# A change to a kernel

A Trainium2 kernel in Tile for eight cores. Each change is traced through the code before it is run; then its result is given, and at the end why.

## The inputs

From the reference program:

~~~python
kernel_name = 'mk_macaron_d1_jaxref_r4_c7fbf4'
~~~

The reference program's inputs, by name, type and shape, before any split over the cores:

~~~text
L0_attn_hidden_states: bfloat16 [8, 512, 256]
L0_attn_Wq: bfloat16 [256, 256]
L0_attn_bq: bfloat16 [256]
L0_attn_Wk: bfloat16 [256, 256]
L0_attn_bk: bfloat16 [256]
L0_attn_Wv: bfloat16 [256, 256]
L0_attn_bv: bfloat16 [256]
L0_ffn_gamma1: bfloat16 [256]
L0_ffn_Wq: bfloat16 [256, 256]
L0_ffn_bq: bfloat16 [256]
L0_ffn_Wdown: bfloat16 [256, 64]
L0_ffn_bdown: bfloat16 [64]
L0_ffn_Wup: bfloat16 [64, 512]
L0_ffn_bup: bfloat16 [512]
L0_ffn_Wo: bfloat16 [256, 256]
L0_ffn_bo: bfloat16 [256]
L0_ffn_gamma2: bfloat16 [256]
L0_ffn_Wg: bfloat16 [256, 8]
L0_ffn_bg: bfloat16 [8]
L0_ffn_We: bfloat16 [8, 256, 256]
~~~

## The kernel

This version passes the check below.

~~~python
import random
import contextlib
import ml_dtypes
import numpy as np
from concourse import bass, mybir
BF = mybir.dt.bfloat16
F32 = mybir.dt.float32
ALU = mybir.AluOpType
AF = mybir.ActivationFunctionType
AX = mybir.AxisListType
def input_shard_spec():
    return {"L0_attn_hidden_states": (("core_a", "core_b", "hbm"), None, None)}
def kernel(tc, ins, outs):
    nc = tc.nc
    out = outs[0]
    x_in = ins["L0_attn_hidden_states"]
    pe, dve, act, pool, sp = nc.tensor, nc.vector, nc.scalar, nc.gpsimd, nc.sync
    bf = ml_dtypes.bfloat16
    part = np.arange(128)
    par = np.stack([(part // 32) % 2 == q for q in range(2)], 1)
    cst = np.concatenate([np.eye(128), -np.eye(128), par], 1).astype(bf)
    cst_d = nc.inline_tensor(cst, "c_cst")
    col = np.arange(512)
    mask_a = np.stack([((part // 16) % 2 == r) for r in range(2)])
    mask_b = np.stack([np.where((col // 16) % 2 == r, 0.0, -1e30) for r in range(2)])
    mask_d = nc.inline_tensor(np.concatenate([mask_a, mask_b], 1).astype(bf), "c_mask")
    RC = (1 + 1e-6) ** -0.5
    B1, B2, B3, B4 = (1.5, 6, 1.5, 3)
    OPT = (0, 1, 1, 1, 1)
    NZ = (0, 0.0)
    PMASK = [(0, 0, 0, 0, 0, 0, 0, 0), (0, 1, 0, 1, 0, 1, 0, 1), (0, 1, 1, 1, 0, 1, 1, 1), (1, 1, 1, 1, 1, 1, 1, 1)][OPT[1]]
    HBENG = [["dve", "dve"], ["dve", "act"], ["act", "act"]][OPT[4]]
    OENG = [{"pool": 0.65}, {"dve": 0.335}][OPT[2]]
    class Bank:
        def __init__(self):
            self.left, self.slot = 0, None
        def f(self, shape=(512,)):
            t = banks[self.slot]
            return t[:] if len(shape) == 1 else t[:].rearrange(
                "p (a b) -> p a b" if len(shape) == 2 else "p (a b c) -> p a b c", **dict(zip("abc", shape)))
        def h(self):
            return bbanks[self.slot][:]
    class Task:
        __slots__ = ("engs", "fn", "deps", "kids", "acq", "uses", "tail", "n", "ready", "end", "eng", "idx", "spare", "nmm", "bias", "prio", "start", "w", "cols", "kw")
    tasks, writer, readers = [], {}, {}
    bias = [0.0]
    release = {}
    def op(engs, fn, r=(), w=(), spare=0, nmm=1, cols=0, kw=1.0):
        t = Task()
        t.engs, t.fn, t.kids, t.n, t.ready, t.idx, t.spare = engs, fn, [], 0, 0.0, len(tasks), spare
        t.nmm, t.bias, t.w, t.cols, t.kw = nmm, bias[0], w, cols, kw
        deps = {}
        for k in r:
            if k in writer:
                deps[writer[k]] = 1
            t.ready = max(t.ready, release.get(k, 0.0)) if not isinstance(k, Bank) else t.ready
        for k in w:
            if k in writer:
                deps[writer[k]] = 1
            for d in readers.get(k, ()):
                deps[d] = 1
        t.deps = list(deps)
        t.uses = {k for k in list(r) + list(w) if isinstance(k, Bank)}
        t.acq = [k for k in t.uses if k.left == 0]
        for k in t.uses:
            k.left += 1
        for k in r:
            readers.setdefault(k, []).append(t)
        for k in w:
            writer[k] = t
            readers[k] = []
        for d in t.deps:
            d.kids.append(t)
        tasks.append(t)
        return t
    def lat(a, b):
        return 0.19 if a != b else (0.02 if a == "pe" else 0.13)
    def run():
        rng = random.Random(NZ[0])
        for t in reversed(tasks):
            c = min(t.engs.values())
            t.tail = c + max([0.19 + k.tail for k in t.kids], default=0.0)
            t.prio = t.tail + t.bias + (rng.gauss(0.0, NZ[1]) if NZ[1] else 0.0)
        names = ["pe", "dve", "act", "pool"]
        free = dict.fromkeys(names, 0.0)
        slots = [(0.0, k) for k in range(8)]
        pend = {t: len(t.deps) for t in tasks}
        avail = [t for t in tasks if not t.deps]
        now, order, done = 0.0, [], 0
        tick, seen, warm = 1.64, 0.0, 0
        slot, block = 62, 0.0
        def at(t, e):
            return max([t.ready] + [d.end + lat(d.eng, e) for d in t.deps])
        while done < len(tasks):
            nxt, hit = [], False
            nfree = sum(1 for f, _ in slots if f <= now)
            for e in names:
                if free[e] > now:
                    nxt.append(free[e])
                    continue
                best = None
                for t in avail:
                    if e not in t.engs:
                        continue
                    a = at(t, e)
                    if a > now:
                        nxt.append(a)
                        continue
                    if t.acq and nfree < len(t.acq) + t.spare:
                        continue
                    mine = now + t.engs[e]
                    if any(max(free[o], at(t, o), now) + c < mine - 1e-9 for o, c in t.engs.items() if o != e):
                        nxt.extend(max(free[o], at(t, o)) for o in t.engs if o != e)
                        continue
                    if best is None or t.prio > best.prio:
                        best = t
                if best is None:
                    continue
                t = best
                hit = True
                t.eng, t.end = e, now + t.engs[e]
                t.start = now
                if e == "pe":
                    while now >= tick:
                        warm = (warm + 1) if seen >= 3060 else 0
                        tick, seen = tick + 3.4133, 0.0
                    seen += t.cols * t.kw
                    if t.cols:
                        t.end = now + t.engs[e] - t.cols / 1200 + t.cols / (1200 if not warm else 2400 if warm == 1 else 1950)
                        free[e] = t.end
                    for _ in range(2 * t.nmm):
                        slot += 1
                        if slot % 256 == 0:
                            here = now + t.engs[e] * _ / (2 * t.nmm)
                            wait = max(0.0, block + 3.65 - here)
                            block = here + wait
                            t.end += wait
                    free[e] = t.end
                free[e] = t.end
                avail.remove(t)
                done += 1
                slots.sort()
                for b in t.acq:
                    b.slot = slots.pop(0)[1]
                nfree -= len(t.acq)
                for b in t.uses:
                    b.left -= 1
                    if b.left == 0:
                        slots.append((t.end + 0.2, b.slot))
                order.append(t)
                for k in t.kids:
                    pend[k] -= 1
                    if pend[k] == 0:
                        avail.append(k)
                        nxt.append(at(k, e))
            if not hit:
                nxt.extend(f for f, _ in slots)
                now = min(x for x in nxt if x > now)
        with tc.manual_schedule():
            for t in order:
                t.fn(t.eng)
    with contextlib.ExitStack() as stack:
        cp = stack.enter_context(tc.sbuf_pool(name="const", bufs=1))
        x0 = cp.tile([128, 4, 256], BF, name="x0")
        xv = x_in.rearrange("o (i p) d -> p (o i) d", p=128)
        act.dma_start(out=x0[:, 0, :], in_=xv[:, 0, :])
        def wload(name, shape, src, eng):
            t = cp.tile(shape, BF, name=name)
            eng.dma_start(out=t[:], in_=src)
            return t
        I = lambda n: ins["L0_" + n]
        row = lambda n: I(n).rearrange("(o n) -> o n", o=1)
        chunk = lambda n: I(n).rearrange("(c p) n -> p c n", p=128)
        colv = lambda n: I(n).rearrange("(c p) -> p c", p=128)
        cst_t = wload("cst", [128, 258], cst_d[:, :], sp)
        ident, nident, mkb = cst_t[:, 0:128], cst_t[:, 128:256], cst_t[:, 256:258]
        act.dma_start(out=x0[:, 1:4, :], in_=xv[:, 1:4, :])
        act.preload_act_table_set("natural_log_exp_and_others")
        g1b = wload("g1b", [128, 2], colv("ffn_gamma1"), sp)
        Wd = wload("Wd", [128, 2, 64], chunk("ffn_Wdown"), sp)
        Wq = wload("Wq", [128, 2, 256], chunk("ffn_Wq"), pool)
        bd = wload("bd", [64, 1], I("ffn_bdown").rearrange("(p o) -> p o", o=1), pool)
        Wu = cp.tile([65, 512], BF, name="Wu")
        sp.dma_start(out=Wu[0:64], in_=I("ffn_Wup")[:, :])
        sp.dma_start(out=Wu[64:65], in_=row("ffn_bup"))
        bq = wload("bq", [1, 256], row("ffn_bq"), sp)
        msk = wload("msk", [2, 640], mask_d[:, :], sp)
        mA, mB = msk[:, 0:128], msk[:, 128:640]
        bo = cp.tile([128, 256], BF, name="bo")
        pool.dma_start(out=bo[:], in_=row("ffn_bo").to_broadcast([128, 256]))
        Wo = wload("Wo", [128, 2, 256], chunk("ffn_Wo"), sp)
        g2b = wload("g2b", [128, 2], colv("ffn_gamma2"), sp)
        Wg = wload("Wg", [128, 2, 8], chunk("ffn_Wg"), sp)
        bgB = cp.tile([128, 8], BF, name="bgB")
        sp.dma_start(out=bgB[:], in_=row("ffn_bg").to_broadcast([128, 8]))
        We = cp.tile([128, 8, 2, 256], BF, name="We")
        for e in range(8):
            sp.dma_start(out=We[:, e], in_=I("ffn_We")[e].rearrange("(c p) n -> p c n", p=128))
        aWq = wload("aWq", [128, 2, 256], chunk("attn_Wq"), sp)
        aWk = wload("aWk", [128, 2, 256], chunk("attn_Wk"), sp)
        aWv = wload("aWv", [128, 2, 256], chunk("attn_Wv"), sp)
        abq = wload("abq", [128, 2], colv("attn_bq"), sp)
        abk = wload("abk", [128, 2], colv("attn_bk"), sp)
        abv = wload("abv", [1, 256], row("attn_bv"), sp)
        ones = cp.tile([128, 128], BF, name="ones")
        dve.memset(ones[:], 1.0)
        eps_t = cp.tile([128, 3], F32, name="eps")
        epss = {}
        for k, v in enumerate((RC * RC * 1e-11, 1e-5, 256e-6)):
            dve.memset(eps_t[:, k:k + 1], v)
            epss[v] = eps_t[:, k:k + 1]
        hdTs, VTs, qps = [], [], []
        for s in range(4):
            t = cp.tile([65, 128], BF, name=f"hdT{s}")
            dve.memset(t[64:65, :], 1.0)
            hdTs.append(t)
            t = cp.tile([128, 8, 32, 2], BF, name=f"qp{s}")
            dve.memset(t[:, :, 16:32, :], 0.0)
            qps.append(t)
        for s in range(4):
            t = cp.tile([128, 16, 48], BF, name=f"VT{s}")
            pool.memset(t[:, :, 32:48], 1.0)
            VTs.append(t)
        pp = stack.enter_context(tc.psum_pool(name="ps", bufs=1))
        banks = [pp.tile([128, 512], F32, name=f"bank{k}") for k in range(8)]
        bbanks = [b[:].bitcast(BF) for b in banks]
        def f32(name, src, key, at, eng="dve"):
            t = cp.tile(list(src.shape), F32, name=name)
            release[key + "b"] = at
            op({eng: 0.1}, lambda e: (dve if e == "dve" else pool).tensor_copy(out=t[:], in_=src), [key + "b"], [key])
            return t
        release.update({("x0", 0): 2.3, ("x0", 1): 3.4, ("x0", 2): 3.4, ("x0", 3): 3.4, "cst": 3.0, "Wdb": 4.3, "Wqb": 4.6, "Wu": 5.8,
                        "bq": 6.5, "msk": 7.2, "bo": 6.5, "Wo": 8.0, "Wgb": 9.5, "bgB": 9.5, "Web": 16.0, "aW": 18.5})
        g1 = f32("g1", g1b[:], "g1", 3.6)
        for c in range(2):
            op({"dve": 0.1}, lambda e, c=c: dve.tensor_scalar(out=Wd[:, c, :], in0=Wd[:, c, :], scalar1=g1[:, c:c + 1], scalar2=RC, op0=ALU.mult, op1=ALU.mult), ["g1", "Wdb"], ["Wd" + "01"[c]])
        for c in range(2):
            op({"dve": 0.15}, lambda e, c=c: dve.tensor_scalar(out=Wq[:, c, :], in0=Wq[:, c, :], scalar1=g1[:, c:c + 1], scalar2=RC, op0=ALU.mult, op1=ALU.mult), ["g1", "Wqb"], ["Wq" + "01"[c]])
        bdf = f32("bdf", bd[:], "bdf", 5.2)
        g2 = f32("g2", g2b[:], "g2", 9.0, "pool")
        for c in range(2):
            op({"pool": 0.15}, lambda e, c=c: pool.tensor_scalar(out=Wg[:, c, :], in0=Wg[:, c, :], scalar1=g2[:, c:c + 1], scalar2=16.0, op0=ALU.mult, op1=ALU.mult), ["g2", "Wgb"], ["Wg" + "01"[c]])
        for ex in range(8):
            for c in range(2):
                op({"pool": 0.53}, lambda e, ex=ex, c=c: pool.tensor_scalar(out=We[:, ex, c, :], in0=We[:, ex, c, :], scalar1=g2[:, c:c + 1], scalar2=0.0, op0=ALU.mult, op1=ALU.add), ["g2", "Web"], [("We", ex, c)])
        mk = f32("mk", mkb, "mk", 3.2, "pool")
        abqf = f32("abqf", abq[:], "abqf", 19.5, "pool")
        abkf = f32("abkf", abk[:], "abkf", 19.5, "pool")
        mbq = cp.tile([128, 2, 2], F32, name="mbq")
        for c in range(2):
            op({"pool": 0.2}, lambda e, c=c: pool.tensor_tensor(out=mbq[:, :, c], in0=mk[:], in1=abqf[:, c:c + 1].to_broadcast([128, 2]), op=ALU.mult), ["mk", "abqf"], [("mbq", c)])
        def wide(t):
            v = t[:]
            while len(v.shape) > 2:
                v = v.rearrange("p a b c -> p (a b c)" if len(v.shape) == 4 else "p a b -> p (a b)")
            return v.bitcast(mybir.dt.uint32)
        E_ = {"dve": dve, "act": act, "pool": pool}
        def copy(e, out, in_):
            (act.copy if e == "act" else E_[e].tensor_copy)(out=out, in_=in_)
        def scale(e, out, in_, s):
            if e == "act":
                act.activation(out=out, in_=in_, func=AF.Copy, scale=s)
            else:
                E_[e].tensor_scalar(out=out, in0=in_, scalar1=s, scalar2=None, op0=ALU.mult)
        tiles = {}
        def T(name, i, shape, dt=BF):
            if (name, i) not in tiles:
                tiles[name, i] = cp.tile(shape, dt, name=f"{name}_{i}")
            return tiles[name, i]
        def stats(xt, kx, i):
            st, mv = T("st", i, [128, 6], F32), T("mv", i, [128, 2], F32)
            op({"dve": 0.335}, lambda e: dve.bn_stats(out=st[:], in_=xt[:, i, :]), [kx], [("st", i)])
            op({"dve": 0.075}, lambda e: dve.bn_aggr(out=mv[:], in_=st[:]), [("st", i)], [("mv", i)])
            return mv
        def rsqrt(i, name, src, ksrc, eps):
            t, r = T(name + "l", i, [128, 1], F32), T(name, i, [128, 1], F32)
            op({"act": 0.19}, lambda e: act.activation(out=t[:], in_=src, func=AF.Ln, bias=epss[eps]), [ksrc], [(name + "l", i)])
            op({"act": 0.1}, lambda e: act.activation(out=r[:], in_=t[:], func=AF.Exp, scale=-0.5), [(name + "l", i)], [(name, i)])
            return r
        def norm(xt, kx, i, mv, r, kr, hb, eng):
            if eng == "dve":
                op({"dve": 0.32}, lambda e: dve.tensor_scalar(out=hb[:], in0=xt[:, i, :], scalar1=mv[:, 0:1], scalar2=r[:], op0=ALU.subtract, op1=ALU.mult), [kx, ("mv", i), kr], [("hb", i)])
            else:
                nb = T("nb", i, [128, 1], F32)
                op({"dve": 0.07}, lambda e: dve.scalar_tensor_tensor(out=nb[:], in0=mv[:, 0:1], scalar=-1.0, in1=r[:], op0=ALU.mult, op1=ALU.mult), [("mv", i), kr], [("nb", i)])
                op({"act": 0.4}, lambda e: act.activation(out=hb[:], in_=xt[:, i, :], func=AF.Identity, scale=r[:], bias=nb[:]), [kx, ("nb", i), kr], [("hb", i)])
        def transpose_in(hb, khb, i, name):
            hT = T(name, i, [128, 2, 128])
            ps = Bank()
            def tr(e):
                for c in range(2):
                    pe.transpose(ps.h()[:, 128 * c:128 * c + 128], hb[:, 128 * c:128 * c + 128], ident)
            op({"pe": 0.215}, tr, [khb, "cst"], [ps], nmm=2, cols=256, kw=1.0)
            op({"act": 0.28, "dve": 0.2}, lambda e: copy(e, hT[:].rearrange("p c n -> p (c n)"), ps.h()[:, 0:256]), [ps], [(name, i)])
            return hT
        def ffn(xt, nx, xo, no, i):
            kx = (nx, i)
            K = lambda n: (n, i)
            W = lambda name, shape, dt=BF: T(name, i, shape, dt)
            hdT, VT, qp = hdTs[i], VTs[i], qps[i]
            mv = stats(xt, kx, i)
            rsc = rsqrt(i, "rsc", mv[:, 1:2], K("mv"), RC * RC * 1e-11)
            hb = W("hb", [128, 256])
            norm(xt, kx, i, mv, rsc, K("rsc"), hb, HBENG[0])
            hT = transpose_in(hb, K("hb"), i, "hT")
            pd, pq, pk = Bank(), Bank(), Bank()
            def f_hd(e):
                for c in range(2):
                    pe.matmul(pd.f()[0:64, 0:128], lhsT=Wd[:, c, :], rhs=hT[:, c, :], start=c == 0, stop=c == 1)
            op({"pe": 0.22}, f_hd, [K("hT"), "Wd0", "Wd1"], [pd], nmm=2, cols=256, kw=1.0)
            op({"act": 0.25}, lambda e: act.activation(out=hdT[0:64, :], in_=pd.f()[0:64, 0:128], func=AF.Identity, bias=bdf[:, 0:1]), [pd, "bdf"], [K("hdT")])
            def f_q(e):
                for c in range(2):
                    pe.matmul(pq.f()[:, 0:256], lhsT=hT[:, c, :], rhs=Wq[:, c, :], start=False, stop=c == 1)
            op({"pe": 0.2}, lambda e: pe.matmul(pq.f()[:, 0:256], lhsT=ones[0:1, :], rhs=bq[0:1, :], start=True, stop=False), ["bq", K("hb")], [pq], cols=256, kw=0.01)
            op({"pe": 0.43}, f_q, [K("hT"), "Wq0", "Wq1"], [pq], nmm=2, cols=512, kw=1.0)
            op({"act": 0.28, "dve": 0.335}, lambda e: copy(e, qp[:, :, 0:16, :].rearrange("p y d q -> p y q d"), pq.f((16, 2, 16))[:, 0:8]), [pq], [K("qp")])
            op({"pe": 0.43}, lambda e: pe.matmul(pk.f(), lhsT=hdT[:], rhs=Wu[:], start=True, stop=True), [K("hdT"), "Wu"], [pk], cols=512, kw=0.5)
            kv = W("kv", [128, 8, 32, 2])
            op({"act": 0.48, "dve": 0.6}, lambda e: copy(e, kv[:].rearrange("p y d q -> p y q d"), pk.f((8, 2, 32))), [pk], [K("kv")])
            qT, kvT = W("qT", [128, 32, 16]), W("kvT", [128, 32, 16])
            op({"dve": 0.33}, lambda e: dve.transpose(out=wide(qT).rearrange("p (t y) -> p y t", y=8), in_=wide(qp).rearrange("p (y d) -> p y d", d=32)), [K("qp")], [K("qT")])
            op({"dve": 0.33}, lambda e: dve.transpose(out=wide(kvT).rearrange("p (t y) -> p y t", y=8), in_=wide(kv).rearrange("p (y d) -> p y d", d=32)), [K("kv")], [K("kvT")])
            S = Bank()
            op({"pe": 0.43}, lambda e: pe.matmul(S.f((16, 32)), lhsT=mA, rhs=mB.rearrange("p (n c) -> p n c", c=32), start=True, stop=False, skip_group_check=True), ["msk", K("qp")], [S], cols=512, kw=0.02)
            def f_s(e):
                sf = S.f((16, 32))
                for pr in range(16):
                    for b in range(4):
                        r = slice(32 * b, 32 * b + 16)
                        pe.matmul(sf[32 * b:32 * b + 32, pr, :], lhsT=qT[r, 2 * pr:2 * pr + 2, :], rhs=kvT[r, 2 * pr:2 * pr + 2, :], start=False, stop=False, skip_group_check=True)
            op({"pe": 0.5}, f_s, [K("qT"), K("kvT")], [S], nmm=64, cols=0, kw=1.0)
            mx = W("mx", [128, 16])
            op({"dve": 0.6}, lambda e: dve.tensor_reduce(out=mx[:], in_=S.f((16, 32)), axis=AX.X, op=ALU.max), [S], [K("mx")])
            op({"dve": 0.6}, lambda e: dve.transpose(out=VT[:, :, 0:32], in_=kvT[:].rearrange("p t h -> p (t h)")), [K("kvT")], [K("VT")])
            op({"pe": 0.43}, lambda e: pe.matmul(S.f((16, 32)), lhsT=nident, rhs=mx[:].unsqueeze(2).to_broadcast([128, 16, 32]), start=False, stop=True, skip_group_check=True), [K("mx")], [S], cols=512)
            Ex, ET = W("E", [128, 8, 32, 2]), W("ET", [128, 8, 32, 2])
            op({"act": 0.48}, lambda e: act.activation(out=Ex[:].rearrange("p y c q -> p y q c"), in_=S.f((8, 2, 32)), func=AF.Exp, scale=0.25), [S], [K("E")])
            op({"dve": 0.33}, lambda e: dve.transpose(out=wide(ET), in_=wide(Ex)), [K("E")], [K("ET")])
            PO = Bank()
            def f_av(e):
                po = PO.f((16, 32))
                for pr in range(16):
                    for b in range(4):
                        r = slice(32 * b, 32 * b + 32)
                        pe.matmul(po[r, pr, :], lhsT=VT[r, pr, 16:48], rhs=ET[r, pr // 2, :, pr % 2], start=pr == 0, stop=True, skip_group_check=True)
            op({"pe": 0.5}, f_av, [K("VT"), K("ET")], [PO], nmm=64, cols=0, kw=1.0)
            Ot, Os = W("Ot", [128, 16, 32], F32), W("Os", [128, 256])
            op({"dve": 0.6}, lambda e: dve.transpose(out=Ot[:], in_=PO.f((32, 16)).rearrange("p t h -> p h t")), [PO], [K("Ot")])
            rc = W("rc", [128, 16], F32)
            op({"dve": 0.165}, lambda e: dve.reciprocal(out=rc[:], in_=Ot[:, :, 16]), [K("Ot")], [K("rc")])
            op(OENG, lambda e: E_[e].tensor_tensor(out=Os[:].rearrange("p (h d) -> p h d", d=16), in0=Ot[:, :, 0:16], in1=rc[:].unsqueeze(2).to_broadcast([128, 16, 16]), op=ALU.mult), [K("Ot"), K("rc")], [K("Os")])
            OsT = transpose_in(Os, K("Os"), i, "OsT")
            rs = rsqrt(i, "rs", mv[:, 1:2], K("mv"), 1e-5)
            nm, u = W("nm", [128, 1], F32), W("u", [128, 256], F32)
            op({"pool": 0.23}, lambda e: pool.tensor_scalar(out=nm[:], in0=mv[:, 0:1], scalar1=rs[:], scalar2=-1.0, op0=ALU.mult, op1=ALU.mult), [K("mv"), K("rs")], [K("nm")])
            op({"pool": 0.53}, lambda e: pool.tensor_scalar(out=u[:], in0=xt[:, i, :], scalar1=rs[:], scalar2=nm[:], op0=ALU.mult, op1=ALU.add), [kx, K("nm"), K("rs")], [K("u")])
            op({"pool": 0.65}, lambda e: pool.tensor_tensor(out=u[:], in0=u[:], in1=bo[:], op=ALU.add), ["bo", K("u")], [K("u")])
            PY = Bank()
            def f_wo(e):
                for c in range(2):
                    pe.matmul(PY.f()[:, 0:256], lhsT=OsT[:, c, :], rhs=Wo[:, c, :], start=c == 0, stop=c == 1)
            op({"pe": 0.43}, f_wo, [K("OsT"), "Wo"], [PY], nmm=2, cols=512, kw=1.0)
            x1, ss, junk = W("x1", [128, 256]), W("ss", [128, 1], F32), W("junk", [128, 256])
            op({"dve": 0.335}, lambda e: dve.tensor_tensor(out=x1[:], in0=PY.f()[:, 0:256], in1=u[:], op=ALU.add), [PY, K("u")], [K("x1")])
            x1T = transpose_in(x1, K("x1"), i, "x1T")
            op({"act": 0.4}, lambda e: act.activation(out=junk[:], in_=x1[:], func=AF.Square, accum_out=ss[:]), [K("x1")], [K("ss"), K("junk")])
            r2 = rsqrt(i, "r2", ss[:], K("ss"), 256e-6)
            z = W("z", [128, 256], F32)
            op({"pool": 0.4}, lambda e: pool.tensor_scalar(out=z[:], in0=x1[:], scalar1=0.5, scalar2=0.0, op0=ALU.mult, op1=ALU.add), [K("x1")], [K("z")])
            op({"pool": 0.65}, lambda e: pool.tensor_tensor(out=z[:], in0=z[:], in1=xt[:, i, :], op=ALU.add), [kx, K("z")], [K("z")])
            pg = Bank()
            def f_g(e):
                p = pg.f()[:, 0:8]
                for c in range(2):
                    pe.matmul(p, lhsT=x1T[:, c, :], rhs=Wg[:, c, :], start=c == 0, stop=c == 1)
            op({"pe": 0.13}, f_g, [K("x1T"), "Wg0", "Wg1"], [pg], nmm=2, cols=0, kw=1.0)
            lg, gm, ge, gs = W("lg", [128, 8], F32), W("gm", [128, 1], F32), W("ge", [128, 8]), W("gs", [128, 1], F32)
            op({"dve": 0.075}, lambda e: dve.scalar_tensor_tensor(out=lg[:], in0=pg.f()[:, 0:8], scalar=r2[:], in1=bgB[:], op0=ALU.mult, op1=ALU.add), [pg, K("r2"), "bgB"], [K("lg")])
            op({"dve": 0.075}, lambda e: dve.tensor_reduce(out=gm[:], in_=lg[:], axis=AX.X, op=ALU.max, negate=True), [K("lg")], [K("gm")])
            op({"act": 0.2}, lambda e: act.activation(out=ge[:], in_=lg[:], func=AF.Exp, bias=gm[:], accum_out=gs[:]), [K("lg"), K("gm")], [K("ge"), K("gs")])
            op({"dve": 0.08}, lambda e: dve.reciprocal(out=gs[:], in_=gs[:]), [K("gs")], [K("gs")])
            op({"dve": 0.07}, lambda e: dve.tensor_scalar(out=gs[:], in0=gs[:], scalar1=r2[:], scalar2=8.0, op0=ALU.mult, op1=ALU.mult), [K("gs"), K("r2")], [K("gs")])
            gB, PM = Bank(), Bank()
            hg = W("hg", [128, 8, 2, 128])
            def f_gb(e):
                for ex in range(8):
                    pe.transpose(gB.h()[:, 128 * ex:128 * ex + 128], ge[:, ex:ex + 1].to_broadcast([128, 128]), ident)
            op({"pe": 0.86}, f_gb, [K("ge")], [gB], nmm=8, cols=1024, kw=1.0)
            for q in range(4):
                es = slice(2 * q, 2 * q + 2)
                def f_hg(e, q=q, es=es):
                    g = gB.h()[:, 256 * q:256 * q + 256].rearrange("p (a n) -> p a n", a=2)
                    dve.tensor_tensor(out=hg[:, es], in0=x1T[:].unsqueeze(1).to_broadcast([128, 2, 2, 128]), in1=g.unsqueeze(2).to_broadcast([128, 2, 2, 128]), op=ALU.mult)
                def f_m(e, q=q):
                    for ex in range(2 * q, 2 * q + 2):
                        for c in range(2):
                            pe.matmul(PM.f()[:, 0:256], lhsT=hg[:, ex, c, :], rhs=We[:, ex, c, :], start=(ex == 0 and c == 0), stop=(ex == 7 and c == 1))
                op({"dve": 0.335}, f_hg, [gB, K("x1T")], [("hg", i, q)])
                op({"pe": 0.86}, f_m, [("hg", i, q)] + [("We", x, c) for x in range(2 * q, 2 * q + 2) for c in range(2)], [PM], nmm=4, cols=1024, kw=1.0)
            op({"dve": 0.335}, lambda e: dve.scalar_tensor_tensor(out=xo[:, i, :], in0=PM.f()[:, 0:256], scalar=gs[:], in1=z[:], op0=ALU.mult, op1=ALU.add), [PM, K("z"), K("gs")], [(no, i)])
        qm = cp.tile([128, 2, 2, 512], BF, name="qm")
        kT = cp.tile([128, 2, 512], BF, name="kT")
        va = cp.tile([128, 4, 256], BF, name="va")
        Pr = cp.tile([128, 4, 4, 8, 128], BF, name="Pr")
        def attn_in(xt, nx, i):
            n0 = 128 * i
            K = lambda n: (n, i)
            kx = (nx, i)
            mv = stats(xt, kx, i)
            rs = rsqrt(i, "rs", mv[:, 1:2], K("mv"), 1e-5)
            hb = T("hb", i, [128, 256])
            norm(xt, kx, i, mv, rs, K("rs"), hb, HBENG[1])
            hT = transpose_in(hb, K("hb"), i, "hT")
            pqk, pv = [Bank(), Bank()], Bank()
            for qk, W in ((0, aWq), (1, aWk)):
                def f_qk(e, qk=qk, W=W):
                    p = pqk[qk].f((4, 128))
                    for c2 in range(2):
                        for c in range(2):
                            pe.matmul(p[:, c2], lhsT=W[:, c, 128 * c2:128 * c2 + 128], rhs=hT[:, c, :], start=c == 0, stop=c == 1, skip_group_check=True)
                op({"pe": 0.35}, f_qk, [K("hT"), "aW"], [pqk[qk]], nmm=4, cols=512)
            for par in range(2):
                def f_qm(e, par=par):
                    dve.scalar_tensor_tensor(out=qm[:, par, :, n0:n0 + 128], in0=pqk[0].f((4, 128))[:, 0:2], scalar=mk[:, par:par + 1], in1=mbq[:, par].unsqueeze(2).to_broadcast([128, 2, 128]), op0=ALU.mult, op1=ALU.add)
                op({"dve": 0.335}, f_qm, [pqk[0], "mk", ("mbq", 0), ("mbq", 1)], [("qm", i, par)])
            for c2 in range(2):
                op({"act": 0.25}, lambda e, c2=c2: act.activation(out=kT[:, c2, n0:n0 + 128], in_=pqk[1].f((4, 128))[:, c2], func=AF.Identity, bias=abkf[:, c2:c2 + 1]), [pqk[1], "abkf"], [("kT", i, c2)])
            def f_v(e):
                p = pv.f()[:, 0:256]
                for c in range(2):
                    pe.matmul(p, lhsT=hT[:, c, :], rhs=aWv[:, c, :], start=c == 0, stop=False)
                pe.matmul(p, lhsT=ones[0:1, :], rhs=abv[0:1, :], start=False, stop=True)
            op({"pe": 0.64}, f_v, [K("hT"), "aW"], [pv], nmm=3, cols=770, kw=0.7)
            op({"act": 0.28, "dve": 0.335}, lambda e: copy(e, va[:, i, :], pv.f()[:, 0:256]), [pv], [K("va")])
        nu = [0]
        def unit(mt, nt):
            s = nu[0] % 4
            nu[0] += 1
            K = lambda n: (n, s)
            U = [Bank(), Bank()]
            def f_u(e):
                for c in range(2):
                    for par in range(2):
                        for r in range(2):
                            pe.matmul(U[r].f((4, 128))[:, 2 * c + par, :], lhsT=kT[64 * r:64 * r + 64, c, 128 * mt:128 * mt + 128],
                                      rhs=qm[64 * r:64 * r + 64, par, c, 128 * nt:128 * nt + 128], start=(c == 0 and par == 0), stop=False, skip_group_check=True)
            op({"pe": 0.43}, f_u, [("kT", mt, 0), ("kT", mt, 1)] + [("qm", nt, p) for p in range(2)], U, spare=OPT[3], nmm=8, cols=512)
            sb, m1, m3 = T("sb", s, [128, 4, 128]), T("m1", s, [128, 4, 128]), T("m3", s, [128, 128])
            E = T("Ea", s, [128, 8, 128])
            ls, r_ = T("ls", s, [128, 128], F32), T("ra", s, [128, 128])
            op({"act": 0.48, "dve": 0.6}, lambda e: copy(e, sb[:].rearrange("p g n -> p (g n)"), U[1].f()), [U[1]], [K("sb")])
            if nu[0] % 4 < OPT[0]:
                sa = T("sa", s, [128, 4, 128])
                op({"act": 0.48, "dve": 0.6}, lambda e: copy(e, sa[:].rearrange("p g n -> p (g n)"), U[0].f()), [U[0]], [K("sa")])
                op({"dve": 0.335}, lambda e: dve.tensor_tensor(out=m1[:], in0=sa[:], in1=sb[:], op=ALU.max), [K("sa"), K("sb")], [K("m1")])
            else:
                op({"dve": 0.6}, lambda e: dve.tensor_tensor(out=m1[:], in0=U[0].f((4, 128)), in1=sb[:], op=ALU.max), [U[0], K("sb")], [K("m1")])
            op({"dve": 0.2}, lambda e: dve.tensor_tensor(out=m1[:, 0:2], in0=m1[:, 0:2], in1=m1[:, 2:4], op=ALU.max), [K("m1")], [K("m1")])
            op({"dve": 0.13}, lambda e: dve.tensor_tensor(out=m3[:], in0=m1[:, 0], in1=m1[:, 1], op=ALU.max), [K("m1")], [K("m3")])
            for r in range(2):
                op({"pe": 0.43}, lambda e, r=r: pe.matmul(U[r].f((4, 128)), lhsT=nident, rhs=m3[:].unsqueeze(1).to_broadcast([128, 4, 128]), start=False, stop=True, skip_group_check=True), [K("m3")], [U[r]], cols=512)
                op({"act": 0.48}, lambda e, r=r: act.activation(out=E[:, 4 * r:4 * r + 4], in_=U[r].f((4, 128)), func=AF.Exp, scale=1.0 / 16), [U[r]], [("Ea", s, r)])
            for r in range(2):
                def f_sum(e, r=r):
                    for g in range(4 * r, 4 * r + 4):
                        pe.matmul(U[0].f()[:, 0:128], lhsT=ident, rhs=E[:, g, :], start=g == 0, stop=g == 7, skip_group_check=True)
                op({"pe": 0.43}, f_sum, [("Ea", s, r)], [U[0]], nmm=4, cols=512, kw=1.0)
            op({"act": 0.16}, lambda e: act.activation(out=ls[:], in_=U[0].f()[:, 0:128], func=AF.Ln), [U[0]], [K("ls")])
            op({"act": 0.2}, lambda e: act.activation(out=r_[:], in_=ls[:], func=AF.Exp, scale=-1.0), [K("ls")], [K("ra")])
            for r in range(2):
                op([{"dve": 0.335}, {"pool": 1.15}][PMASK[2 * (s % 4) + r]], lambda e, r=r: E_[e].tensor_tensor(out=Pr[:, mt, nt, 4 * r:4 * r + 4], in0=E[:, 4 * r:4 * r + 4], in1=r_[:].unsqueeze(1).to_broadcast([128, 4, 128]), op=ALU.mult), [("Ea", s, r), K("ra")], [("Pr", mt, nt, r)])
        def ctx(xt, nx, xo, no, nt):
            ps = Bank()
            def f_c(e):
                for r in range(2):
                    for c in range(2):
                        for par in range(2):
                            g = 4 * c + 2 * r + par
                            for mt in range(4):
                                pe.matmul(ps.f()[:, 32 * g:32 * g + 32], lhsT=Pr[:, mt, nt, 4 * r + 2 * c + par, :], rhs=va[:, mt, 32 * g:32 * g + 32], start=mt == 0, stop=mt == 3, skip_group_check=True)
            op({"pe": 0.86}, f_c, [("Pr", m, nt, r) for m in range(4) for r in range(2)] + [("va", m) for m in range(4)], [ps], nmm=32, cols=200, kw=4)
            op({"dve": 0.335}, lambda e: dve.tensor_tensor(out=xo[:, nt, :], in0=ps.f()[:, 0:256], in1=xt[:, nt, :], op=ALU.add), [ps, (nx, nt)], [(no, nt)])
        xa = cp.tile([128, 4, 256], F32, name="xa")
        xb = cp.tile([128, 4, 256], F32, name="xb")
        xc = cp.tile([128, 4, 256], BF, name="xc")
        for i in range(4):
            bias[0] = B1 * (3 - i)
            ffn(x0, "x0", xa, "xa", i)
            attn_in(xa, "xa", i)
        for m, n in [(0, 0), (1, 0), (0, 1), (1, 1), (2, 0), (2, 1), (0, 2), (1, 2), (2, 2), (3, 0), (3, 1), (3, 2), (0, 3), (1, 3), (2, 3), (3, 3)]:
            bias[0] = B2 * (3 - n) + B3 * (3 - m)
            unit(m, n)
        for n in range(4):
            bias[0] = B4 * (3 - n)
            ctx(xa, "xa", xb, "xb", n)
            ffn(xb, "xb", xc, "xc", n)
        run()
        every = cp.tile([128, 4, 8, 256], BF, name="every")
        ov = out.rearrange("r (i p) d -> p i r d", p=128)
        with tc.collective(replica_groups=[list(range(8))], shared_outs=[every[:]], sems=4) as cc:
            incs = []
            for i in range(4):
                incs.append(cc.remote_dma_broadcast_einops(every[:, i], xc[:, i, :], remote_sem=cc.sems[i], repeat="R p f -> S p R f"))
            for i in range(4):
                cc.wait_inc(cc.sems[i], incs[i], acquire=[every[:, i]])
        for i in range(4):
            for k, eng in ((0, sp), (1, act)):
                eng.dma_start(out=ov[:, i, 4 * k:4 * k + 4, :], in_=every[:, i, 4 * k:4 * k + 4, :])
~~~

## The check

Each version is built for the chip and then run in the instruction-level simulator with its race detector on. The run must end, and the outputs must be finite and agree with the reference within bounds. A version can fail by a data race, a semaphore race, a deadlock, NaN or inf, wrong values, a read of memory that it has not written, or a refusal by the build. The simulator fills memory that was never written with NaN and refuses most reads of bytes that still belong to an earlier tile. Tile gives a tile its slot at its first write; tiles of one tag take their slots in the order in which the code first writes them, while other ready work may be reordered; a deadlock over slots is found when the kernel is built.

## Change 1, to the kernel above

~~~diff
--- before.py
+++ after.py
@@ -3,6 +3,8 @@
 import ml_dtypes
 import numpy as np
 from concourse import bass, mybir
+from concourse.libnrt import CoreAddress
+from concourse.replica_groups import get_dma_mask_from_physical, logical_to_physical_core_id
 BF = mybir.dt.bfloat16
 F32 = mybir.dt.float32
 ALU = mybir.AluOpType
@@ -499,11 +501,19 @@
         every = cp.tile([128, 4, 8, 256], BF, name="every")
         ov = out.rearrange("r (i p) d -> p i r d", p=128)
         with tc.collective(replica_groups=[list(range(8))], shared_outs=[every[:]], sems=4) as cc:
-            incs = []
-            for i in range(4):
-                incs.append(cc.remote_dma_broadcast_einops(every[:, i], xc[:, i, :], remote_sem=cc.sems[i], repeat="R p f -> S p R f"))
-            for i in range(4):
-                cc.wait_inc(cc.sems[i], incs[i], acquire=[every[:, i]])
+            for arm in tc.SwitchCoreId([mybir.EngineType.Pool], n=128):
+                rank = arm.logical % 8
+                phys = [logical_to_physical_core_id(arm.logical - rank + r, arm.node_id_4) for r in range(8)]
+                to = CoreAddress.from_physical(phys[0])
+                masks = [get_dma_mask_from_physical(p, phys[0]) for p in phys]
+                for i in range(4):
+                    if rank:
+                        cc.remote_dma(every[:, i, rank], xc[:, i, :], remote_sem=cc.sems[i], pid=to.pnc, routing_id=to.rid, dma_engine_mask=masks[rank])
+                if rank == 0:
+                    cc.wait_entry_barrier(synchronizes=[every[:]])
+                    for i in range(4):
+                        cc.wait_inc(cc.sems[i], sum(m.bit_count() for m in masks[1:]), acquire=[every[:, i]])
         for i in range(4):
-            for k, eng in ((0, sp), (1, act)):
-                eng.dma_start(out=ov[:, i, 4 * k:4 * k + 4, :], in_=every[:, i, 4 * k:4 * k + 4, :])
+            sp.dma_start(out=ov[:, i, 1:4, :], in_=every[:, i, 1:4, :])
+            act.dma_start(out=ov[:, i, 4:8, :], in_=every[:, i, 4:8, :])
+            sp.dma_start(out=ov[:, i, 0, :], in_=xc[:, i, :])
~~~

### Trace

1. The diff, hunk by hunk.
- Imports: adds `CoreAddress`, `get_dma_mask_from_physical` and `logical_to_physical_core_id`. No buffer is touched.
- Exchange: `remote_dma_broadcast_einops` and the common `wait_inc` loop are replaced by a per-core switch on the Pool engine. It touches `every` [128,4,8,256], `xc` [128,4,256] and `cc.sems[0..3]`.
- Output: two DMAs per block of four rows each become three, covering rows 1:4 and 4:8 from `every` and row 0 from `xc`. No pool, tag or PSUM bank changes.

2. Names and shapes in the switch. `rank = arm.logical % 8`; for logical core 13, rank is 5 and `arm.logical - rank` is 8, so `phys` lists cores 8 to 15 and `to` names core 8. For logical core 0, `phys` lists cores 0 to 7. `every[:, i, rank]` is [128,256] bf16 and `xc[:, i, :]` is [128,256] bf16, so source and destination shapes agree. With n=128 each arm is an independent program for Pool, and only the arm of the running core executes.

3. Does the semaphore target agree with the senders? Rank 0 waits on `sum(m.bit_count() for m in masks[1:])`. Senders are ranks 1 to 7, each passing `dma_engine_mask=masks[rank]` with the same `phys[0]` as target. For i=0 there are seven transfers onto `cc.sems[0]`; i=2 uses `sems[2]`, i=3 uses `sems[3]`. One increment for each selected engine makes the sum the full total, so no proper subset of senders can meet it. Whether `remote_dma` increments by mask bits is inside the builder and left out; the Trainium skill's "DMA: Bandwidth & Descriptors" says that an ordinary DMA's semaphore counts its participating engines, which fits the form of the sum. Each semaphore carries one block only, so block 1 cannot fill the count of block 0.

4. Can a sender write `every` on rank 0 before that core is ready? Rank 0 issues no remote DMA, and its arm has `cc.wait_entry_barrier(synchronizes=[every[:]])` before the waits. On ranks 1 to 7 there is no explicit entry wait before `remote_dma`; the passing code had none before its broadcast either, and how the collective gates a send is in unprinted lines. On rank 0, `every` has no local writer, and no earlier tile's bytes are reused, because pool `const` has bufs=1 and a distinct name for each tile. A message that lands early would still land in unused bytes. The semaphore clear is the part that rests on the builder, and it cannot be settled here.

5. Is rank 0's read ordered? `cc.wait_inc(cc.sems[i], ..., acquire=[every[:, i]])` runs on Pool within the arm, and later SP and ACT DMAs read `every[:, i, 1:4, :]` and `every[:, i, 4:8, :]`. The acquire names those bytes, so Tile has a Pool access to order them behind. For i=0, rows 1 to 7 come from seven senders; for i=3 the same holds. Row 0 of `every` is written by nobody, and nobody reads it: `sp.dma_start(out=ov[:, i, 0, :], in_=xc[:, i, :])` takes the core's own rows. On rank 0 those belong at row 0. Rank 0 therefore produces eight right rows for each block.

6. The row slices 1:4, 4:8 and 0 cover 0 to 7 without overlap, so the three output writes do not collide. Both SBUF and DRAM sides are [128, rows, 256] with matching shapes and partitions taken from dim 0, which is the form the skill's DMA rules ask for. SP and ACT both issue plain copies without a cast, which HWDGE allows. Reading `xc` from a remote DMA and from an SP DMA together is read against read.

7. What does a core of rank 1 do? In its arm, `if rank` is true four times, for i=0 to 3. Each call writes `every[:, i, 1]` on the core named by `to`, which is rank 0, not on itself. `if rank == 0` is false, so there is no explicit barrier wait and no `wait_inc`. The loop after the collective lies outside the switch and outside any rank test: `sp.dma_start(out=ov[:, i, 1:4, :], in_=every[:, i, 1:4, :])`. This runs on rank 1 too.

8. Who writes rank 1's local `every[:, 0, 1:4]`? Looking for writers of `every`: the tile is created right before the collective, no memset names it, no compute task names it, and the removed broadcast was the only thing that filled it on each core. All remaining remote writes go to `phys[0]`. So on ranks 1 to 7 no byte of `every` is ever written, and rows 1 to 7 of `out` are copied from unwritten SBUF. The case is the same for rank 4 (i=2) and rank 7 (i=3).

9. Does anything narrow which core's `out` matters? `out` is `outs[0]`, and its view `ov` has all eight rows on every core. In the passing code every core gathered all rows and wrote all of them, which makes the output a full copy for each core. The printed lines give only `input_shard_spec`; which cores' outputs the check compares is not shown. If only core 0 counted, step 5 would give a right result there, but the reads on the other seven cores would still occur in the simulated run.

10. What value moves? Memory that was never written is filled with NaN by the simulator. The DMA on ranks 1 to 7 therefore carries NaN into rows 1 to 7 of `out`. In addition, row 0 on rank 3 receives rank 3's own `xc`, which belongs at row 3: finite but misplaced. The NaN covers seven rows of eight and stands beside it on each of those cores.

11. Could a hang come first? Rank 0's wait needs seven senders on each semaphore; ranks 1 to 7 each issue four unconditional sends after their own `xc` is ready, and none of them waits on rank 0's output. No cycle shows in the printed lines. The compute part before the exchange is untouched.

12. Weighing. The exchange towards rank 0 looks sound as printed. The certain defect, on every schedule, is that seven cores copy a never-written `every` to their outputs, which the simulator shows as NaN. A report as a read of unwritten memory is the nearest alternative. The misplaced row 0 ranks behind both. A pass stays possible if only core 0's output is examined and the other cores' copies are tolerated. The forecast is NaN in the outputs of ranks 1 to 7.

Verdict before the run: it produces NaN or inf (chance of passing: 36 in 100).

### Result

The version read memory that it had not written, or went out of bounds.

~~~text
concourse.bass_interp.WorkerFailure: Worker process crashed during simulation: 2 (exit code 1), 7 (exit code 1), 8 (exit code 1)
Worker 2 raised RuntimeError: Attempt to read data for sbuf tensor every_2761 (id: 211) accessed memory that's uninitialized
(The other workers' errors are in this exception's `raised`, and on stderr.)
~~~

## Why change 1 failed

Another version passed the same check. Against the failing version:

~~~diff
--- before.py
+++ after.py
@@ -501,19 +501,19 @@
         every = cp.tile([128, 4, 8, 256], BF, name="every")
         ov = out.rearrange("r (i p) d -> p i r d", p=128)
         with tc.collective(replica_groups=[list(range(8))], shared_outs=[every[:]], sems=4) as cc:
-            for arm in tc.SwitchCoreId([mybir.EngineType.Pool], n=128):
+            for arm in tc.SwitchCoreId([mybir.EngineType.Pool, mybir.EngineType.SP, mybir.EngineType.Activation], n=128):
                 rank = arm.logical % 8
                 phys = [logical_to_physical_core_id(arm.logical - rank + r, arm.node_id_4) for r in range(8)]
                 to = CoreAddress.from_physical(phys[0])
                 masks = [get_dma_mask_from_physical(p, phys[0]) for p in phys]
-                for i in range(4):
-                    if rank:
+                if rank:
+                    for i in range(4):
                         cc.remote_dma(every[:, i, rank], xc[:, i, :], remote_sem=cc.sems[i], pid=to.pnc, routing_id=to.rid, dma_engine_mask=masks[rank])
-                if rank == 0:
+                else:
                     cc.wait_entry_barrier(synchronizes=[every[:]])
                     for i in range(4):
                         cc.wait_inc(cc.sems[i], sum(m.bit_count() for m in masks[1:]), acquire=[every[:, i]])
-        for i in range(4):
-            sp.dma_start(out=ov[:, i, 1:4, :], in_=every[:, i, 1:4, :])
-            act.dma_start(out=ov[:, i, 4:8, :], in_=every[:, i, 4:8, :])
-            sp.dma_start(out=ov[:, i, 0, :], in_=xc[:, i, :])
+                    for i in range(4):
+                        sp.dma_start(out=ov[:, i, 0, :], in_=xc[:, i, :])
+                        act.dma_start(out=ov[:, i, 1:4, :], in_=every[:, i, 1:4, :])
+                        sp.dma_start(out=ov[:, i, 4:8, :], in_=every[:, i, 4:8, :])
~~~

The message says a worker read bytes of `every` that were uninitialized; that rule is the simulator's. Every sender addresses `to = CoreAddress.from_physical(phys[0])`, and `if rank:` keeps rank 0 from sending, so `every` is filled on rank 0 only, in rows 1 to 7. The old broadcast, which filled all eight rows on every core, is gone. Yet `sp.dma_start(out=ov[:, i, 1:4, :], in_=every[:, i, 1:4, :])` and its `act` counterpart for rows 4:8 stand after the switch, so ranks 1 to 7 run them on their own unwritten `every`. No wait can help, since no count there stands for any data. Workers 2, 7 and 8 are likely three of those seven, counted from 1; the message does not give ranks.

The repair moves the three output DMAs into the `else:` arm and adds SP and Activation to `SwitchCoreId`, so those queues branch too. That removes the reads rather than hiding them.

On a chip (not run) the reads would copy leftover SBUF bytes into `out` on ranks 1 to 7. The passing version never writes `out` there and still passes, so those copies likely do not count, and rank 0's rows would be right. The damage is then likely the checker's objection only, unless a caller uses the other cores' outputs.

The trace in hindsight. The cause was reached in steps 7 and 8, but the predicted symptom was not the reported one. Step 10's "carries NaN into rows 1 to 7 of `out`" and step 12's forecast of NaN in the outputs are false: the simulator refused the read itself, which step 12 ranked only as "the nearest alternative".

Step 5's "runs on Pool within the arm" and "Tile has a Pool access to order them behind" are false: by default `cc.wait_inc` executes nothing, and this core's later accesses to the `acquire=` buffer wait for the count themselves. The step's conclusion that rank 0's read is ordered still stands.

Steps 3, 4 and 9 rested on left-out lines. The passing version keeps the same count, sends and barrier, which settles them for the simulator only, and shows that rank 0's `out` suffices. Step 10's misplaced row 0 is absent from the passing version.

To carry over. When an all-core broadcast becomes a gather to one core, check each later read of the gathered buffer outside the rank switch: every other core still executes it, and its own copy may have no writer.
